# Convolution recast as uniform 32×32 PE tiles, with row loading moved from the sync queue to the scalar queue

A Trainium2 kernel in raw Bass, reviewed for correctness before it was run.

## The reference

~~~python
import numpy as np
import jax
import jax.numpy as jnp
def _softmax(x, axis=-1):
    return jax.nn.softmax(x, axis=axis)
def _gelu(x):
    return jax.nn.gelu(x, approximate=True)
def _silu(x):
    return jax.nn.silu(x)
def _sigmoid(x):
    return jax.nn.sigmoid(x)
def _layernorm(x, axis=-1, eps=1e-5):
    m = jnp.mean(x, axis=axis, keepdims=True)
    v = jnp.var(x, axis=axis, keepdims=True)
    return (x - m) / jnp.sqrt(v + eps)
def _scatter_add(tgt, idx, src, axis=0):
    return tgt.at[idx].add(src)
def _segment_sum(src, seg, n):
    return jax.ops.segment_sum(src, seg, n)
kernel_name = 'mk_conv_preact_d2_conv_nchw8_71512b'
def setup_inputs(seed: int = 0):
    np.random.seed(seed)
    _w = jnp.asarray
    def _rec_inputs():
        import jax
        import jax.numpy as jnp
        _gk = jax.random.key(seed)
        x = -9.629e-05 + 1 * jax.random.normal(jax.random.fold_in(_gk, 1), (8, 8, 1024, 1024), jnp.float32)
        return x
    x = _rec_inputs()
    def _L0_conv_setup():
        import jax, jax.numpy as jnp
        import numpy as np
        import math
        B, C_IN, C_OUT = (32, 8, 8)
        H, W = (1024, 1024)
        KH, KW = (3, 3)
        STRIDE = 1
        PAD = 1
        key = jax.random.key(seed)
        k1, k2, k3 = jax.random.split(key, 3)
        stdv = math.sqrt(1.0 / (C_IN * KH * KW))
        x = jax.random.normal(k1, (B, C_IN, H, W), dtype=jnp.float32)
        weight = jax.random.uniform(k2, (C_OUT, C_IN, KH, KW), dtype=jnp.float32, minval=-stdv, maxval=stdv)
        bias = jax.random.uniform(k3, (C_OUT,), dtype=jnp.float32, minval=-stdv, maxval=stdv)
        return {'input': x, 'weight': weight, 'bias': bias}
    _L0_conv_all = _L0_conv_setup()
    _L0_conv_in = {k: v for k, v in _L0_conv_all.items() if k in ('weight', 'bias', )}
    del _L0_conv_all
    def _L1_conv_setup():
        import jax, jax.numpy as jnp
        import numpy as np
        key = jax.random.key(seed)
        k1, k2, k3 = jax.random.split(key, 3)
        x = jax.random.normal(k1, (16, 8, 1024, 1024), dtype=jnp.float32)
        weight = jax.random.normal(k2, (8, 8, 3, 3), dtype=jnp.float32) * 0.1
        bias = jax.random.normal(k3, (8,), dtype=jnp.float32) * 0.1
        return {'x': x, 'weight': weight, 'bias': bias}
    _L1_conv_all = _L1_conv_setup()
    _L1_conv_in = {k: v for k, v in _L1_conv_all.items() if k in ('weight', 'bias', )}
    del _L1_conv_all
    return {
        "x": x,
        "L0_conv_weight": _L0_conv_in["weight"],
        "L0_conv_bias": _L0_conv_in["bias"],
        "L1_conv_weight": _L1_conv_in["weight"],
        "L1_conv_bias": _L1_conv_in["bias"],
    }
def reference(x, L0_conv_weight, L0_conv_bias, L1_conv_weight, L1_conv_bias):
    import jax
    import jax.numpy as jnp
    def _L0_conv_ref(input, weight, bias):
        import jax, jax.numpy as jnp
        import numpy as np
        import math
        B, C_IN, C_OUT = (32, 8, 8)
        H, W = (1024, 1024)
        KH, KW = (3, 3)
        STRIDE = 1
        PAD = 1
        out = jax.lax.conv_general_dilated(input, weight, window_strides=(STRIDE, STRIDE), padding=[(PAD, PAD), (PAD, PAD)], dimension_numbers=('NCHW', 'OIHW', 'NCHW'))
        return out + bias[None, :, None, None]
    def _L1_conv_ref(x, weight, bias):
        import jax, jax.numpy as jnp
        import numpy as np
        out = jax.lax.conv_general_dilated(x, weight, window_strides=(1, 1), padding=((1, 1), (1, 1)), dimension_numbers=('NCHW', 'OIHW', 'NCHW'))
        return out + bias[None, :, None, None]
    def _gn(v, G=4, eps=1e-5):
        B_, C_, H_, W_ = v.shape
        g = v.reshape(B_, G, C_ // G, H_, W_)
        m = jnp.mean(g, axis=(2, 3, 4), keepdims=True)
        s = jnp.var(g, axis=(2, 3, 4), keepdims=True)
        return ((g - m) / jnp.sqrt(s + eps)).reshape(v.shape)
    def _ln_c(v, eps=1e-6):
        m = jnp.mean(v, axis=1, keepdims=True)
        s = jnp.var(v, axis=1, keepdims=True)
        return (v - m) / jnp.sqrt(s + eps)
    def _ln_t(v, eps=1e-5):
        m = jnp.mean(v, axis=-1, keepdims=True)
        s = jnp.var(v, axis=-1, keepdims=True)
        return (v - m) / jnp.sqrt(s + eps)
    def _to_tokens(v):
        B_, C_, H_, W_ = v.shape
        return v.reshape(B_, C_, H_ * W_).transpose(0, 2, 1)
    def _from_tokens(t, like):
        B_, C_, H_, W_ = like.shape
        return t.transpose(0, 2, 1).reshape(B_, C_, H_, W_)
    x = x + _L0_conv_ref(_gn(x), L0_conv_weight, L0_conv_bias)
    x = x + _L1_conv_ref(_gn(x), L1_conv_weight, L1_conv_bias)
    return x
_drawn_inputs = setup_inputs
def setup_inputs(seed=0):
    import zlib
    import numpy as np
    out = dict(_drawn_inputs(seed))
    spreads = {}
    factors = {}
    for name, (base, spread) in spreads.items():
        noise = np.random.default_rng([zlib.crc32(name.encode()), seed]).standard_normal(out[name].shape)
        drawn = base * np.exp(spread * noise) if base else spread * noise
        out[name] = jnp.asarray(drawn.astype(out[name].dtype))
    for name, factor in factors.items():
        out[name] = (out[name] * factor).astype(out[name].dtype)
    return out
~~~

## The kernel before

This version passed the check below.

~~~python
from contextlib import ExitStack
import concourse.bass as bass
from concourse import mybir
F32 = mybir.dt.float32
ALU = mybir.AluOpType
ACT = mybir.ActivationFunctionType
AX_X = mybir.AxisListType.X
P = 128
CH = 8
IMAGES = 8
SIDE = 1024
GROUPS = 4
GROUP_CH = CH // GROUPS
GROUP_SIZE = GROUP_CH * SIDE * SIDE
EPS = 1e-5
BANK = 512
KW = 3
ROWS = P // CH
HALF = P // 2
TILE = P // 4
BLOCKS = SIDE // ROWS
UNITS = BLOCKS // 2
TRIP = 4
TRIPS = UNITS // TRIP
SLOTS = 2 * TRIP
LAST_SLOT = SLOTS - 1
PASSES = 2 * IMAGES
WHOLE, SPLIT = range(2)
HALVES = SIDE // BANK
RING = 4
EVICTS = 3
FREE = 6
STAT_ROWS = 256
STATS = CH * SIDE // STAT_ROWS
STAT_SLOTS = 4
STAT_PARTS = STAT_ROWS * SIDE // P // BANK
PER_GROUP = STATS * STAT_PARTS // GROUPS
MID_PARTS = UNITS * 2 * HALVES
STAT_UNITS = sorted(list(range(0, 60, 2)) + [31, 33])
STAT_AHEAD = 2
assert len(STAT_UNITS) == STATS
MEETS_WHOLE = ((2, 0, 0, 2), (3, 0, 1, 1), (4, 0, 2, 0), (5, 1, 3, 0), (6, 2, 3, 0), (7, 3, 3, 0))
MEETS_MAIN = ((0, 0, 2, 0), (1, 1, 3, 0), (2, 2, 3, 0), (3, 3, 3, 0))
MEETS_ABOVE = ((2, 0, 0, 2), (3, 0, 1, 1))
BANDS = 2 * 2 * (len(MEETS_WHOLE) + len(MEETS_MAIN) + len(MEETS_ABOVE))
def stat_at(g):
    return [i for i in range(STATS) if STAT_UNITS[i] == g]
def conv_preact_blocks(nc: bass.Bass, x: bass.AP, taps: bass.AP, bias_in: bass.AP,
                       group_sums: bass.AP, out: bass.AP):
    mid = nc.dram_tensor("mid_dram", (IMAGES, SIDE * CH, SIDE), F32).ap()
    x_rows = x.rearrange("n c h w -> (n c h) w")
    x_by_row = x.rearrange("n c h w -> h n c w")
    out_by_row = out.rearrange("n c h w -> h n c w")
    with ExitStack() as ctx:
        def sb(name, shape, dt=F32):
            return ctx.enter_context(nc.sbuf_tensor(name, shape, dt))
        def sem(name):
            return ctx.enter_context(nc.semaphore(name))
        x_tile = sb("x_tile", [P, SLOTS, SIDE + 2])
        out_tile = sb("out_tile", [P, RING, 2, SIDE])
        stat_tile = sb("stat_tile", [P, STAT_SLOTS, STAT_PARTS * BANK])
        head = sb("head", [P, SIDE])
        pad_row = sb("pad_row", [P, SIDE])
        zeros = sb("zeros", [P, SIDE])
        one = sb("one", [P, TILE])
        ones = sb("ones", [P, SLOTS, 2])
        band = sb("band", [P, 2, 2, KW, TILE])
        ident = sb("ident", [P, 2, TILE])
        is_first = sb("is_first", [P, 1])
        is_above = sb("is_above", [P, 1])
        same_group = sb("same_group", [P, P])
        bias_col = sb("bias_col", [P, 2])
        own_group = sb("own_group", [P, GROUPS])
        mid_group = sb("mid_group", [P, GROUPS])
        average = sb("average", [P, P])
        wts = sb("wts", [P, 2, KW, TILE])
        plain = sb("plain", [P, KW, TILE])
        bias = sb("bias", [P, 1])
        bn_x = sb("bn_x", [P, STATS * STAT_PARTS, 6])
        bn_mid = sb("bn_mid", [P, MID_PARTS, 6])
        mv_x = sb("mv_x", [P, GROUPS, 2])
        mv_mid = sb("mv_mid", [P, 2])
        share = sb("share", [P, GROUPS])
        mean = sb("mean", [P, GROUPS])
        shift = sb("shift", [P, GROUPS])
        var = sb("var", [P, GROUPS])
        root = sb("root", [P, GROUPS])
        rstd = sb("rstd", [P, GROUPS])
        newton = sb("newton", [P, GROUPS])
        picked = sb("picked", [P, 2, GROUPS])
        own_mean = sb("own_mean", [P, 1])
        own_rstd = sb("own_rstd", [P, 1])
        taken = sb("taken", [P, 1])
        above = sb("above", [P, 1])
        conv = ctx.enter_context(nc.psum_tensor("conv", [P, 2, 2, SIDE], F32))
        setup_loaded = sem("setup_loaded")
        SETUP = 16 * (BANDS + 2)
        bands_zeroed = sem("bands_zeroed")
        constants = sem("constants")
        CONSTANTS = 1 + 6 + 2 + 2
        rows_loaded = [sem(f"rows_loaded{s}") for s in range(SLOTS)]
        head_loaded, last_pad_loaded = sem("head_loaded"), sem("last_pad_loaded")
        stored = [sem(f"stored{s}") for s in range(RING)]
        stat_loaded = [sem(f"stat_loaded{s}") for s in range(STAT_SLOTS)]
        stat_used = sem("stat_used")
        unit_begun, results_seen = sem("unit_begun"), sem("results_seen")
        sums_begun, rows_wanted = sem("sums_begun"), sem("rows_wanted")
        half_added, conv_done = sem("half_added"), sem("conv_done")
        evicted, mid_taken = sem("evicted"), sem("mid_taken")
        mean_share, mean_summed = sem("mean_share"), sem("mean_summed")
        var_share, var_summed, var_read = sem("var_share"), sem("var_summed"), sem("var_read")
        root_done = sem("root_done")
        mean_known, pad_row_filled = sem("mean_known"), sem("pad_row_filled")
        taken_known, bias_summed = sem("taken_known"), sem("bias_summed")
        pads_written, wts_ready = sem("pads_written"), sem("wts_ready")
        chain = sem("chain")
        def units_through(n, g):
            return 2 * UNITS * n + (g + 1)
        def blocks_through(n, g):
            return 16 * (2 * TRIPS * n + (g // TRIP + 1))
        def stores_before(n, g):
            return 32 * (2 * UNITS // RING * n + g // RING)
        def evicts_through(n, g, parts):
            return EVICTS * 2 * UNITS * n + (EVICTS * g + parts + FREE)
        block = ctx.enter_context(nc.Block())
        @block.sync
        def _(sp):
            def load_stat(n, i, used):
                s = i % STAT_SLOTS
                if used is not None:
                    sp.wait_ge(stat_used, used)
                    sp.sem_inc(rows_wanted)
                sp.dma_start(stat_tile[:, s],
                             x_rows[bass.ds((n * STATS + i) * STAT_ROWS, STAT_ROWS), :]
                             .rearrange("(p a) w -> p (a w)", p=P)).then_inc(stat_loaded[s], 16)
            def rows_of(layer, n, first, rows):
                if layer == 0:
                    return x_by_row[first:first + rows, bass.ds(n, 1)].rearrange("r n c w -> r (n c) w")
                return mid[bass.ds(n, 1), CH * first:CH * (first + rows), :] \
                    .rearrange("n a w -> (n a) w")
            def load_block(layer, n, b):
                first = ROWS * b + 1
                rows = ROWS - 1 if b == BLOCKS - 1 else ROWS
                sp.dma_start(x_tile[0:CH * rows, b % SLOTS, 1:SIDE + 1],
                             rows_of(layer, n, first, rows)).then_inc(rows_loaded[b % SLOTS], 16)
            def load_head(layer, n):
                sp.dma_start(head[P - CH:P, :], rows_of(layer, n, 0, 1)).then_inc(head_loaded, 16)
            def load_last_pad(layer, n):
                sp.wait_ge(pad_row_filled, 2 * n + (layer + 1))
                sp.sem_inc(rows_wanted)
                sp.dma_start(x_tile[P - CH:P, LAST_SLOT, 1:SIDE + 1], pad_row[0:CH, :]) \
                    .then_inc(last_pad_loaded, 16)
            def image(n, last_image):
                for g in range(2 * UNITS):
                    layer, u = divmod(g, UNITS)
                    if not last_image:
                        for i in stat_at(g):
                            load_stat(n + 1, i, STATS * n + (STATS + i + 1 - STAT_SLOTS))
                    sp.wait_ge(conv_done, units_through(n, g))
                    sp.sem_inc(rows_wanted)
                    if g == UNITS:
                        for s in range(RING):
                            sp.wait_ge(stored[s], stores_before(n, UNITS + s))
                            sp.sem_inc(rows_wanted)
                    if g == UNITS - TRIP:
                        for s in range(RING):
                            sp.wait_ge(stored[s], stores_before(n, UNITS - TRIP - RING + s))
                            sp.sem_inc(rows_wanted)
                    if u == 0:
                        if layer == 0:
                            sp.wait_ge(stored[0], stores_before(n, RING))
                            sp.sem_inc(rows_wanted)
                            load_head(1, n)
                        elif not last_image:
                            load_head(0, n + 1)
                    def load(to, of):
                        at = g + to
                        if at // UNITS < 2:
                            load_block(at // UNITS, n, 2 * (at % UNITS) + of)
                        elif not last_image:
                            load_block(0, n + 1, 2 * (at % UNITS) + of)
                    if (g + TRIP - 1) % UNITS == UNITS - 1:
                        load_last_pad(layer, n)
                        load(TRIP, 0)
                        sp.wait_ge(last_pad_loaded, 32 * n + 16 * (layer + 1))
                        sp.sem_inc(rows_wanted)
                        load(TRIP - 1, 1)
                    else:
                        load(TRIP - 1, 1)
                        load(TRIP, 0)
            for i in range(STAT_SLOTS):
                load_stat(0, i, None)
            for i in range(STAT_SLOTS, STATS):
                load_stat(0, i, i + 1 - STAT_SLOTS)
                if i == STATS - STAT_SLOTS:
                    load_head(0, 0)
                    for b in range(LAST_SLOT):
                        load_block(0, 0, b)
            with sp.Fori(0, IMAGES - 1) as n:
                image(n, False)
            image(IMAGES - 1, True)
            for s in range(RING):
                sp.wait_ge(stored[s], stores_before(IMAGES - 1, 2 * UNITS + s))
                sp.sem_inc(rows_wanted)
        @block.gpsimd
        def _(pool):
            pool.memset(ident[:, :, :], 0.0)
            pool.memset(is_first[:, :], 0.0)
            pool.memset(is_above[:, :], 0.0)
            pool.memset(average[:, :], 1.0 / P)
            pool.memset(one[:, :], 1.0).then_inc(constants, 1)
            made = [1]
            def alone(instruction):
                made[0] += 1
                instruction.then_inc(constants, 1)
                pool.wait_ge(constants, made[0])
            pool.wait_ge(constants, 1)
            for h in range(2):
                part = slice(HALF * h, HALF * (h + 1))
                alone(pool.affine_select(ident[part, WHOLE], one[part, :], [[-1, TILE]],
                                         ALU.is_equal, 0.0, -3 * CH, 1))
                for q, moved in ((2 * h, CH), (2 * h + 1, -3 * CH)):
                    part = slice(TILE * q, TILE * (q + 1))
                    alone(pool.affine_select(ident[part, SPLIT], one[part, :], [[-1, TILE]],
                                             ALU.is_equal, 0.0, moved, 1))
            part = slice(P - TILE, P)
            alone(pool.affine_select(is_first[part, :], one[part, 0:1], [[0, 1]],
                                     ALU.is_ge, 0.0, -3 * CH, 1))
            alone(pool.affine_select(is_above[part, :], one[part, 0:1], [[0, 1]],
                                     ALU.is_ge, 0.0, 3 * CH - 1, -1))
            pool.wait_ge(setup_loaded, SETUP)
            alone(pool.tensor_scalar(own_group[:, :], same_group[:, 0:CH:GROUP_CH],
                                     float(ROWS * GROUP_CH), 0.0, ALU.mult, ALU.add))
            alone(pool.tensor_scalar(mid_group[:, :], same_group[:, 0:CH:GROUP_CH],
                                     float(ROWS * GROUP_CH * GROUPS), 0.0, ALU.mult, ALU.add))
            def store(n, g, i):
                layer, u = divmod(g, UNITS)
                row = ROWS * (2 * u + i)
                if layer == 0:
                    to = mid[bass.ds(n, 1), CH * row:CH * (row + ROWS), :].rearrange("n a w -> (n a) w")
                else:
                    to = out_by_row[row:row + ROWS, bass.ds(n, 1)].rearrange("r n c w -> r (n c) w")
                pool.wait_ge(evicted, evicts_through(n, g, EVICTS if i else 1))
                pool.sem_inc(results_seen)
                pool.dma_start(to, out_tile[:, g % RING, i]).then_inc(stored[g % RING], 16)
            with pool.Fori(0, IMAGES) as n:
                for g in range(2 * UNITS):
                    if g % UNITS == 0:
                        pool.wait_ge(mean_known, 2 * n + (g // UNITS + 1))
                        pool.sem_inc(results_seen)
                        pool.tensor_scalar(pad_row[0:CH, :], zeros[0:CH, :], own_mean[0:CH, 0:1],
                                           None, ALU.add).then_inc(pad_row_filled, 1)
                    for i in range(2):
                        store(n, g, i)
        @block.scalar
        def _(act):
            act.dma_start(bias_col[:, :], bias_in).then_inc(setup_loaded, 16)
            act.dma_start(same_group[:, :], group_sums[:, 0, :]).then_inc(setup_loaded, 16)
            act.sem_inc(evicted, FREE)
            act.wait_ge(bands_zeroed, 1)
            def load_taps(layer, kind, start, met):
                r, lo, hi, tap = met
                act.dma_start(band[start + CH * r:start + CH * (r + 1), layer, kind, :,
                                   CH * lo:CH * (hi + 1)],
                              taps[layer, :, :, CH * tap:CH * (tap + hi - lo + 1)]) \
                   .then_inc(setup_loaded, 16)
            for layer in range(2):
                for h in range(2):
                    for met in MEETS_WHOLE:
                        load_taps(layer, WHOLE, HALF * h, met)
                    for met in MEETS_MAIN:
                        load_taps(layer, SPLIT, HALF * h, met)
                    for met in MEETS_ABOVE:
                        load_taps(layer, SPLIT, HALF * h + TILE, met)
            def evict(n, g, first_image):
                layer, u = divmod(g, UNITS)
                slot, parity = g % RING, g % 2
                act.wait_ge(conv_done, units_through(n, g))
                if g >= RING or not first_image:
                    act.wait_ge(stored[slot], stores_before(n, g))
                if layer == 0 and u >= RING:
                    act.wait_ge(mid_taken, UNITS * n + (u - RING + 1))
                if layer == 1 and u < RING:
                    act.wait_ge(mid_taken, UNITS * n + (UNITS + u - RING + 1))
                act.activation(out_tile[:, slot, 0], conv[:, parity, 0], ACT.Identity,
                               bias=bias[:, 0:1]).then_inc(evicted, 1)
                act.activation(out_tile[HALF:P, slot, 1], conv[0:HALF, parity, 1], ACT.Identity,
                               bias=bias[0:HALF, 0:1]).then_inc(evicted, 1)
                act.activation(out_tile[0:HALF, slot, 1], conv[HALF:P, parity, 1], ACT.Identity,
                               bias=bias[HALF:P, 0:1]).then_inc(evicted, 1)
            def image(n, first_image):
                for layer in range(2):
                    act.wait_ge(var_read, 2 * n + (layer + 1))
                    act.activation(root[:, :], var[:, :], ACT.Sqrt).then_inc(root_done, 1)
                    act.wait_ge(wts_ready, 2 * n + (layer + 1))
                    for u in range(UNITS):
                        evict(n, layer * UNITS + u, first_image)
            image(0, True)
            with act.Fori(1, IMAGES) as n:
                image(n, False)
        @block.tensor
        def _(pe):
            def sums(p):
                pe.wait_ge(evicted, EVICTS * UNITS * p + (FREE - EVICTS))
                pe.wait_ge(mean_share, p + 1)
                pe.sem_inc(unit_begun)
                nc.tensor.matmul(conv[:, 0, 0, 0:GROUPS], average[:, :], share[:, :], start=True,
                                 stop=True).then_inc(mean_summed, 1)
                pe.wait_ge(var_share, p + 1)
                pe.sem_inc(unit_begun)
                nc.tensor.matmul(conv[:, 0, 0, 0:GROUPS], average[:, :], share[:, :], start=True,
                                 stop=True).then_inc(var_summed, 1)
                pe.wait_ge(taken_known, p + 1)
                pe.sem_inc(unit_begun)
                for j in range(P // TILE):
                    for kw in range(KW):
                        last = nc.tensor.matmul(
                            conv[TILE * j:TILE * (j + 1), 0, 0, GROUPS:GROUPS + 1],
                            plain[0:HALF, kw], taken[0:HALF, :],
                            start=(kw == 0), stop=(kw == KW - 1))
                last.then_inc(bias_summed, 1)
            def rows_of(first, rows, slot, c, kw):
                at = c * BANK + kw
                return x_tile[first:first + rows, slot, at:at + BANK]
            def columns_of(parity, i, quarter, c):
                column = TILE * ((quarter + 2 * i) % 4)
                return conv[column:column + TILE, parity, i, c * BANK:(c + 1) * BANK]
            def whole(parity, j, c, kw):
                for i in range(2):
                    for h in range(2):
                        part = slice(HALF * h, HALF * (h + 1))
                        nc.tensor.matmul(columns_of(parity, i, 2 * h + 1, c), wts[part, WHOLE, kw],
                                         rows_of(HALF * h, HALF, 2 * j + i, c, kw),
                                         start=(kw == 0), stop=(kw == KW - 1))
            def split(parity, j, c, kw):
                first, end = c == 0 and kw == 0, c == 1 and kw == KW - 1
                for i in range(2):
                    slot = 2 * j + i
                    for h in range(2):
                        part = slice(HALF * h, HALF * h + TILE)
                        nc.tensor.matmul(columns_of(parity, i, 2 * h, c), wts[part, SPLIT, kw],
                                         rows_of(HALF * h, TILE, slot, c, kw), start=first, stop=end)
                        q = 1 if h else 3
                        part = slice(TILE * q, TILE * (q + 1))
                        above = slot if h else (slot - 1) % SLOTS
                        last = nc.tensor.matmul(columns_of(parity, i, 2 * h, 1 - c),
                                                wts[part, SPLIT, kw],
                                                rows_of(TILE * q, TILE, above, 1 - c, kw),
                                                start=first, stop=end)
                return last
            def convolve(p, t, j):
                parity = j % 2
                for i in range(2):
                    pe.wait_ge(rows_loaded[2 * j + i], 16 * (TRIPS * p + t) + 16)
                pe.wait_ge(evicted, EVICTS * (UNITS * p + TRIP * t) + (EVICTS * (j - 1) + FREE))
                pe.sem_inc(unit_begun)
                whole(parity, j, 0, 0)
                split(parity, j, 0, 0)
                whole(parity, j, 0, 1)
                split(parity, j, 0, 1)
                whole(parity, j, 0, 2)
                split(parity, j, 0, 2).then_inc(half_added, 1)
                whole(parity, j, 1, 0)
                pe.wait_ge(half_added, UNITS * p + TRIP * t + (j + 1))
                pe.sem_inc(unit_begun)
                split(parity, j, 1, 0)
                whole(parity, j, 1, 1)
                split(parity, j, 1, 1)
                whole(parity, j, 1, 2)
                last = split(parity, j, 1, 2)
                last.then_inc(conv_done, 1)
            pe.wait_ge(setup_loaded, SETUP)
            pe.wait_ge(constants, CONSTANTS)
            with pe.Fori(0, PASSES) as p:
                sums(p)
                pe.wait_ge(pads_written, p + 1)
                pe.wait_ge(wts_ready, p + 1)
                pe.sem_inc(unit_begun)
                with pe.Fori(0, TRIPS) as t:
                    for j in range(TRIP):
                        convolve(p, t, j)
        @block.vector
        def _(dve):
            AT_START, FOR_IMAGE = 1, 26
            begun, steps = [0], [0]
            def after_all(instruction):
                steps[0] += 1
                return instruction.then_inc(chain, 1)
            def wait_for_all():
                dve.wait_ge(chain, begun[0] + steps[0])
            def take_x(n, i, turn):
                s = i % STAT_SLOTS
                dve.wait_ge(stat_loaded[s], 16 * (n * (STATS // STAT_SLOTS) + turn))
                for q in range(STAT_PARTS):
                    last = dve.bn_stats(bn_x[:, i * STAT_PARTS + q, :],
                                        stat_tile[:, s, q * BANK:(q + 1) * BANK])
                last.then_inc(stat_used, 1)
            def take_mid(n, u):
                for i in range(2):
                    dve.wait_ge(evicted, evicts_through(n, u, EVICTS if i else 1))
                    for h in range(HALVES):
                        last = dve.bn_stats(bn_mid[:, (2 * u + i) * HALVES + h, :],
                                            out_tile[:, u % RING, i, h * BANK:(h + 1) * BANK])
                last.then_inc(mid_taken, 1)
            def mean_shares(layer):
                if layer == 0:
                    for g in range(GROUPS):
                        last = dve.bn_aggr(mv_x[:, g, :],
                                           bn_x[:, g * PER_GROUP:(g + 1) * PER_GROUP, :]
                                           .rearrange("p a b -> p (a b)"))
                    after_all(last)
                    wait_for_all()
                    dve.tensor_copy(share[:, :], mv_x[:, :, 0]).then_inc(mean_share, 1)
                else:
                    after_all(dve.bn_aggr(mv_mid[:, :], bn_mid[:, :, :].rearrange("p a b -> p (a b)")))
                    wait_for_all()
                    dve.tensor_scalar(share[:, :], mid_group[:, :], mv_mid[:, 0:1], None, ALU.mult) \
                       .then_inc(mean_share, 1)
            def var_shares(p, layer):
                dve.wait_ge(mean_summed, p + 1)
                after_all(dve.tensor_copy(mean[:, :], conv[:, 0, 0, 0:GROUPS]))
                wait_for_all()
                if layer == 0:
                    after_all(dve.tensor_tensor(shift[:, :], mv_x[:, :, 0], mean[:, :], ALU.subtract))
                else:
                    after_all(dve.tensor_scalar(shift[:, :], mean[:, :], mv_mid[:, 0:1], None,
                                                ALU.subtract))
                wait_for_all()
                after_all(dve.tensor_tensor(shift[:, :], shift[:, :], shift[:, :], ALU.mult))
                wait_for_all()
                if layer == 0:
                    dve.tensor_tensor(share[:, :], shift[:, :], mv_x[:, :, 1], ALU.add) \
                       .then_inc(var_share, 1)
                else:
                    dve.scalar_tensor_tensor(share[:, :], shift[:, :], mv_mid[:, 1:2],
                                             mid_group[:, :], ALU.add, ALU.mult) \
                       .then_inc(var_share, 1)
            def variance(p):
                dve.wait_ge(var_summed, p + 1)
                dve.tensor_scalar(var[:, :], conv[:, 0, 0, 0:GROUPS], EPS, None, ALU.add) \
                   .then_inc(var_read, 1)
            def make_weights(p, layer):
                dve.tensor_tensor(picked[:, 0], own_group[:, :], mean[:, :], ALU.mult)
                dve.wait_ge(root_done, p + 1)
                after_all(dve.reciprocal(rstd[:, :], root[:, :]))
                wait_for_all()
                dve.tensor_reduce(own_mean[:, :], picked[:, 0], AX_X, ALU.add).then_inc(mean_known, 1)
                after_all(dve.tensor_tensor(newton[:, :], rstd[:, :], rstd[:, :], ALU.mult))
                wait_for_all()
                after_all(dve.tensor_tensor(newton[:, :], newton[:, :], var[:, :], ALU.mult))
                wait_for_all()
                dve.tensor_scalar(taken[:, :], own_mean[:, :], -1.0, None, ALU.mult)
                after_all(dve.tensor_scalar(newton[:, :], newton[:, :], -0.5, 1.5, ALU.mult, ALU.add))
                wait_for_all()
                after_all(dve.tensor_tensor(rstd[:, :], rstd[:, :], newton[:, :], ALU.mult))
                wait_for_all()
                after_all(dve.tensor_tensor(picked[:, 1], own_group[:, :], rstd[:, :], ALU.mult))
                wait_for_all()
                after_all(dve.tensor_reduce(own_rstd[:, :], picked[:, 1], AX_X, ALU.add))
                wait_for_all()
                dve.tensor_scalar(plain[:, :, :], band[:, layer, WHOLE], own_rstd[:, 0:1], None,
                                  ALU.mult).then_inc(taken_known, 1)
                after_all(dve.tensor_scalar(wts[:, :, :, :], band[:, layer], own_rstd[:, 0:1], None,
                                            ALU.mult))
                wait_for_all()
                dve.tensor_tensor(wts[:, :, 1], wts[:, :, 1], ident[:, :], ALU.add)
            def write_pads(p):
                part = slice(P - TILE, P)
                dve.tensor_tensor(above[:, :], own_mean[:, :], is_above[:, :], ALU.mult)
                dve.tensor_scalar(x_tile[:, :, 0:SIDE + 2:SIDE + 1], ones[:, :, :],
                                  own_mean[:, 0:1], None, ALU.mult)
                after_all(dve.engine_nop())
                wait_for_all()
                dve.wait_ge(head_loaded, 16 * (p + 1))
                dve.tensor_scalar(x_tile[part, LAST_SLOT, 1:SIDE + 1], head[part, :],
                                  is_first[part, 0:1], above[part, 0:1], ALU.mult, ALU.add) \
                   .then_inc(pads_written, 1)
            def make_bias(p, layer):
                dve.wait_ge(bias_summed, p + 1)
                dve.tensor_scalar(bias[:, :], conv[:, 0, 0, GROUPS:GROUPS + 1],
                                  bias_col[:, layer:layer + 1], None, ALU.add).then_inc(wts_ready, 1)
            def sums_of(n, layer):
                p = 2 * n + layer
                mean_shares(layer)
                var_shares(p, layer)
                variance(p)
                make_weights(p, layer)
                write_pads(p)
                make_bias(p, layer)
            def image(n, last_image):
                begun[0] = FOR_IMAGE * n + AT_START
                steps[0] = 0
                dve.wait_ge(stat_used, STATS * n + STATS)
                dve.sem_inc(sums_begun)
                sums_of(n, 0)
                for g in range(2 * UNITS):
                    if g == UNITS:
                        dve.wait_ge(mid_taken, UNITS * n + UNITS)
                        dve.sem_inc(sums_begun)
                        sums_of(n, 1)
                    if g < UNITS:
                        take_mid(n, g)
                    if not last_image:
                        for i in stat_at(g - STAT_AHEAD):
                            take_x(n + 1, i, i // STAT_SLOTS + 1)
                assert steps[0] == FOR_IMAGE, steps
            after_all(dve.memset(band[:, :, :, :, :], 0.0))
            wait_for_all()
            dve.engine_nop().then_inc(bands_zeroed, 1)
            dve.memset(head[:, :], 0.0)
            dve.memset(zeros[:, :], 0.0)
            dve.memset(ones[:, :, :], 1.0)
            with dve.Fori(0, STATS // STAT_SLOTS) as k:
                for s in range(STAT_SLOTS):
                    dve.wait_ge(stat_loaded[s], 16 * (k + 1))
                    for q in range(STAT_PARTS):
                        last = dve.bn_stats(
                            bn_x[:, bass.ds(k * (STAT_SLOTS * STAT_PARTS) + (s * STAT_PARTS + q), 1), :]
                            .rearrange("p a b -> p (a b)"),
                            stat_tile[:, s, q * BANK:(q + 1) * BANK])
                    last.then_inc(stat_used, 1)
            dve.wait_ge(setup_loaded, SETUP)
            dve.wait_ge(constants, CONSTANTS)
            with dve.Fori(0, IMAGES - 1) as n:
                image(n, False)
            image(IMAGES - 1, True)
def _taps(weight, np):
    return np.transpose(np.asarray(weight)[:, :, ::-1, :], (1, 3, 2, 0)).reshape(CH, KW, -1)
def _group_sums(np):
    channel, row = np.arange(P) % CH, np.arange(P) // CH
    same = (channel[:, None] // GROUP_CH) == (channel[None, :] // GROUP_CH)
    inner = (row >= 1) & (row <= ROWS - 2)
    parts = (same / (ROWS * GROUP_CH), same * inner[:, None] / GROUP_SIZE,
             same * (row == 0)[:, None] / GROUP_SIZE,
             same * (row == ROWS - 1)[:, None] / GROUP_SIZE)
    return np.ascontiguousarray(np.stack(parts, axis=1), dtype=np.float32)
def kernel(x, L0_conv_weight, L0_conv_bias, L1_conv_weight, L1_conv_bias):
    import numpy as np
    import concourse.bacc as bacc
    from concourse.bass_utils import run_bass_kernel_spmd
    biases = np.stack([np.asarray(L0_conv_bias), np.asarray(L1_conv_bias)], axis=1)
    arrays = {
        "x_dram": np.ascontiguousarray(x),
        "taps_dram": np.ascontiguousarray(np.stack([_taps(L0_conv_weight, np),
                                                    _taps(L1_conv_weight, np)])),
        "bias_dram": np.ascontiguousarray(np.tile(biases, (ROWS, 1))),
        "group_sums_dram": _group_sums(np),
    }
    nc = bacc.Bacc("TRN2", target_bir_lowering=False, num_devices=1)
    args = [nc.dram_tensor(name, a.shape, mybir.dt.from_np(a.dtype), kind="ExternalInput").ap()
            for name, a in arrays.items()]
    out = nc.dram_tensor("out_dram", (IMAGES, CH, SIDE, SIDE), F32, kind="ExternalOutput").ap()
    conv_preact_blocks(nc, *args, out)
    result = run_bass_kernel_spmd(nc, [arrays], core_ids=[0])
    return result.results[0]["out_dram"]
~~~

## The change

The convolution drops its mixed scheme of 64-row and 32-row matmuls. Every four-row output quarter is now built from one 32-partition MAIN tile and one 32-partition ABOVE tile, so all sixteen 32×32 positions of the PE array are used. The scalar engine issues the block, head and last-pad loads right after it evicts the unit whose slots became free. The sync queue is left with the statistics loads, paced by `conv_done`.

~~~diff
--- before.py
+++ after.py
@@ -24,9 +24,10 @@
 TRIPS = UNITS // TRIP
 SLOTS = 2 * TRIP
 LAST_SLOT = SLOTS - 1
 PASSES = 2 * IMAGES
-WHOLE, SPLIT = range(2)
+MAIN, ABOVE = range(2)
+QUARTERS = P // TILE
 HALVES = SIDE // BANK
 RING = 4
 EVICTS = 3
 FREE = 6
@@ -38,12 +39,10 @@
 MID_PARTS = UNITS * 2 * HALVES
 STAT_UNITS = sorted(list(range(0, 60, 2)) + [31, 33])
 STAT_AHEAD = 2
 assert len(STAT_UNITS) == STATS
-MEETS_WHOLE = ((2, 0, 0, 2), (3, 0, 1, 1), (4, 0, 2, 0), (5, 1, 3, 0), (6, 2, 3, 0), (7, 3, 3, 0))
-MEETS_MAIN = ((0, 0, 2, 0), (1, 1, 3, 0), (2, 2, 3, 0), (3, 3, 3, 0))
-MEETS_ABOVE = ((2, 0, 0, 2), (3, 0, 1, 1))
-BANDS = 2 * 2 * (len(MEETS_WHOLE) + len(MEETS_MAIN) + len(MEETS_ABOVE))
+MEETS = (((0, 0, 2, 0), (1, 1, 3, 0), (2, 2, 3, 0), (3, 3, 3, 0)), ((2, 0, 0, 2), (3, 0, 1, 1)))
+BANDS = 2 * QUARTERS * sum(len(m) for m in MEETS)
 def stat_at(g):
     return [i for i in range(STATS) if STAT_UNITS[i] == g]
 def conv_preact_blocks(nc: bass.Bass, x: bass.AP, taps: bass.AP, bias_in: bass.AP,
                        group_sums: bass.AP, out: bass.AP):
@@ -73,9 +72,9 @@
         own_group = sb("own_group", [P, GROUPS])
         mid_group = sb("mid_group", [P, GROUPS])
         average = sb("average", [P, P])
         wts = sb("wts", [P, 2, KW, TILE])
-        plain = sb("plain", [P, KW, TILE])
+        plain = sb("plain", [P, 2, KW, TILE])
         bias = sb("bias", [P, 1])
         bn_x = sb("bn_x", [P, STATS * STAT_PARTS, 6])
         bn_mid = sb("bn_mid", [P, MID_PARTS, 6])
         mv_x = sb("mv_x", [P, GROUPS, 2])
@@ -96,16 +95,17 @@
         setup_loaded = sem("setup_loaded")
         SETUP = 16 * (BANDS + 2)
         bands_zeroed = sem("bands_zeroed")
         constants = sem("constants")
-        CONSTANTS = 1 + 6 + 2 + 2
+        CONSTANTS = 1 + 2 * QUARTERS + 2 + 2
         rows_loaded = [sem(f"rows_loaded{s}") for s in range(SLOTS)]
         head_loaded, last_pad_loaded = sem("head_loaded"), sem("last_pad_loaded")
         stored = [sem(f"stored{s}") for s in range(RING)]
         stat_loaded = [sem(f"stat_loaded{s}") for s in range(STAT_SLOTS)]
         stat_used = sem("stat_used")
         unit_begun, results_seen = sem("unit_begun"), sem("results_seen")
-        sums_begun, rows_wanted = sem("sums_begun"), sem("rows_wanted")
+        sums_begun = sem("sums_begun")
+        rows_wanted, rows_asked = sem("rows_wanted"), sem("rows_asked")
         half_added, conv_done = sem("half_added"), sem("conv_done")
         evicted, mid_taken = sem("evicted"), sem("mid_taken")
         mean_share, mean_summed = sem("mean_share"), sem("mean_summed")
         var_share, var_summed, var_read = sem("var_share"), sem("var_summed"), sem("var_read")
@@ -132,77 +132,22 @@
                     sp.sem_inc(rows_wanted)
                 sp.dma_start(stat_tile[:, s],
                              x_rows[bass.ds((n * STATS + i) * STAT_ROWS, STAT_ROWS), :]
                              .rearrange("(p a) w -> p (a w)", p=P)).then_inc(stat_loaded[s], 16)
-            def rows_of(layer, n, first, rows):
-                if layer == 0:
-                    return x_by_row[first:first + rows, bass.ds(n, 1)].rearrange("r n c w -> r (n c) w")
-                return mid[bass.ds(n, 1), CH * first:CH * (first + rows), :] \
-                    .rearrange("n a w -> (n a) w")
-            def load_block(layer, n, b):
-                first = ROWS * b + 1
-                rows = ROWS - 1 if b == BLOCKS - 1 else ROWS
-                sp.dma_start(x_tile[0:CH * rows, b % SLOTS, 1:SIDE + 1],
-                             rows_of(layer, n, first, rows)).then_inc(rows_loaded[b % SLOTS], 16)
-            def load_head(layer, n):
-                sp.dma_start(head[P - CH:P, :], rows_of(layer, n, 0, 1)).then_inc(head_loaded, 16)
-            def load_last_pad(layer, n):
-                sp.wait_ge(pad_row_filled, 2 * n + (layer + 1))
-                sp.sem_inc(rows_wanted)
-                sp.dma_start(x_tile[P - CH:P, LAST_SLOT, 1:SIDE + 1], pad_row[0:CH, :]) \
-                    .then_inc(last_pad_loaded, 16)
-            def image(n, last_image):
-                for g in range(2 * UNITS):
-                    layer, u = divmod(g, UNITS)
-                    if not last_image:
-                        for i in stat_at(g):
-                            load_stat(n + 1, i, STATS * n + (STATS + i + 1 - STAT_SLOTS))
-                    sp.wait_ge(conv_done, units_through(n, g))
+            def image(n):
+                for i in range(STATS):
+                    sp.wait_ge(conv_done, units_through(n, STAT_UNITS[i] - 1) if STAT_UNITS[i] else
+                               2 * UNITS * n + 1)
                     sp.sem_inc(rows_wanted)
-                    if g == UNITS:
-                        for s in range(RING):
-                            sp.wait_ge(stored[s], stores_before(n, UNITS + s))
-                            sp.sem_inc(rows_wanted)
-                    if g == UNITS - TRIP:
-                        for s in range(RING):
-                            sp.wait_ge(stored[s], stores_before(n, UNITS - TRIP - RING + s))
-                            sp.sem_inc(rows_wanted)
-                    if u == 0:
-                        if layer == 0:
-                            sp.wait_ge(stored[0], stores_before(n, RING))
-                            sp.sem_inc(rows_wanted)
-                            load_head(1, n)
-                        elif not last_image:
-                            load_head(0, n + 1)
-                    def load(to, of):
-                        at = g + to
-                        if at // UNITS < 2:
-                            load_block(at // UNITS, n, 2 * (at % UNITS) + of)
-                        elif not last_image:
-                            load_block(0, n + 1, 2 * (at % UNITS) + of)
-                    if (g + TRIP - 1) % UNITS == UNITS - 1:
-                        load_last_pad(layer, n)
-                        load(TRIP, 0)
-                        sp.wait_ge(last_pad_loaded, 32 * n + 16 * (layer + 1))
-                        sp.sem_inc(rows_wanted)
-                        load(TRIP - 1, 1)
-                    else:
-                        load(TRIP - 1, 1)
-                        load(TRIP, 0)
+                    load_stat(n + 1, i, STATS * n + (STATS + i + 1 - STAT_SLOTS))
             for i in range(STAT_SLOTS):
                 load_stat(0, i, None)
             for i in range(STAT_SLOTS, STATS):
                 load_stat(0, i, i + 1 - STAT_SLOTS)
-                if i == STATS - STAT_SLOTS:
-                    load_head(0, 0)
-                    for b in range(LAST_SLOT):
-                        load_block(0, 0, b)
             with sp.Fori(0, IMAGES - 1) as n:
-                image(n, False)
-            image(IMAGES - 1, True)
+                image(n)
             for s in range(RING):
                 sp.wait_ge(stored[s], stores_before(IMAGES - 1, 2 * UNITS + s))
-                sp.sem_inc(rows_wanted)
         @block.gpsimd
         def _(pool):
             pool.memset(ident[:, :, :], 0.0)
             pool.memset(is_first[:, :], 0.0)
@@ -214,15 +159,12 @@
                 made[0] += 1
                 instruction.then_inc(constants, 1)
                 pool.wait_ge(constants, made[0])
             pool.wait_ge(constants, 1)
-            for h in range(2):
-                part = slice(HALF * h, HALF * (h + 1))
-                alone(pool.affine_select(ident[part, WHOLE], one[part, :], [[-1, TILE]],
-                                         ALU.is_equal, 0.0, -3 * CH, 1))
-                for q, moved in ((2 * h, CH), (2 * h + 1, -3 * CH)):
-                    part = slice(TILE * q, TILE * (q + 1))
-                    alone(pool.affine_select(ident[part, SPLIT], one[part, :], [[-1, TILE]],
+            for q in range(QUARTERS):
+                part = slice(TILE * q, TILE * (q + 1))
+                for kind, moved in ((MAIN, CH), (ABOVE, -3 * CH)):
+                    alone(pool.affine_select(ident[part, kind], one[part, :], [[-1, TILE]],
                                              ALU.is_equal, 0.0, moved, 1))
             part = slice(P - TILE, P)
             alone(pool.affine_select(is_first[part, :], one[part, 0:1], [[0, 1]],
                                      ALU.is_ge, 0.0, -3 * CH, 1))
@@ -264,16 +206,61 @@
                                    CH * lo:CH * (hi + 1)],
                               taps[layer, :, :, CH * tap:CH * (tap + hi - lo + 1)]) \
                    .then_inc(setup_loaded, 16)
             for layer in range(2):
-                for h in range(2):
-                    for met in MEETS_WHOLE:
-                        load_taps(layer, WHOLE, HALF * h, met)
-                    for met in MEETS_MAIN:
-                        load_taps(layer, SPLIT, HALF * h, met)
-                    for met in MEETS_ABOVE:
-                        load_taps(layer, SPLIT, HALF * h + TILE, met)
-            def evict(n, g, first_image):
+                for q in range(QUARTERS):
+                    for kind in (MAIN, ABOVE):
+                        for met in MEETS[kind]:
+                            load_taps(layer, kind, TILE * q, met)
+            def rows_of(layer, n, first, rows):
+                if layer == 0:
+                    return x_by_row[first:first + rows, bass.ds(n, 1)].rearrange("r n c w -> r (n c) w")
+                return mid[bass.ds(n, 1), CH * first:CH * (first + rows), :] \
+                    .rearrange("n a w -> (n a) w")
+            def load_block(layer, n, b):
+                first = ROWS * b + 1
+                rows = ROWS - 1 if b == BLOCKS - 1 else ROWS
+                act.dma_start(x_tile[0:CH * rows, b % SLOTS, 1:SIDE + 1],
+                             rows_of(layer, n, first, rows)).then_inc(rows_loaded[b % SLOTS], 16)
+            def load_head(layer, n):
+                act.dma_start(head[P - CH:P, :], rows_of(layer, n, 0, 1)).then_inc(head_loaded, 16)
+            def load_last_pad(layer, n):
+                act.wait_ge(pad_row_filled, 2 * n + (layer + 1))
+                act.sem_inc(rows_asked)
+                act.dma_start(x_tile[P - CH:P, LAST_SLOT, 1:SIDE + 1], pad_row[0:CH, :]) \
+                    .then_inc(last_pad_loaded, 16)
+            def load_next(n, g, last_image):
+                layer, u = divmod(g, UNITS)
+                if g == UNITS:
+                    for s in range(RING):
+                        act.wait_ge(stored[s], stores_before(n, UNITS + s))
+                        act.sem_inc(rows_asked)
+                if g == UNITS - TRIP:
+                    for s in range(RING):
+                        act.wait_ge(stored[s], stores_before(n, UNITS - TRIP - RING + s))
+                        act.sem_inc(rows_asked)
+                if layer == 1 and u == 0 and not last_image:
+                    load_head(0, n + 1)
+                if layer == 0 and u == RING:
+                    act.wait_ge(stored[0], stores_before(n, RING))
+                    act.sem_inc(rows_asked)
+                    load_head(1, n)
+                def load(to, of):
+                    at = g + to
+                    if at // UNITS < 2:
+                        load_block(at // UNITS, n, 2 * (at % UNITS) + of)
+                    elif not last_image:
+                        load_block(0, n + 1, 2 * (at % UNITS) + of)
+                if (g + TRIP - 1) % UNITS == UNITS - 1:
+                    load_last_pad(layer, n)
+                    load(TRIP, 0)
+                    act.wait_ge(last_pad_loaded, 32 * n + 16 * (layer + 1))
+                    act.sem_inc(rows_asked)
+                    load(TRIP - 1, 1)
+                else:
+                    load(TRIP - 1, 1)
+                    load(TRIP, 0)
+            def evict(n, g, first_image, last_image):
                 layer, u = divmod(g, UNITS)
                 slot, parity = g % RING, g % 2
                 act.wait_ge(conv_done, units_through(n, g))
                 if g >= RING or not first_image:
@@ -287,18 +274,23 @@
                 act.activation(out_tile[HALF:P, slot, 1], conv[0:HALF, parity, 1], ACT.Identity,
                                bias=bias[0:HALF, 0:1]).then_inc(evicted, 1)
                 act.activation(out_tile[0:HALF, slot, 1], conv[HALF:P, parity, 1], ACT.Identity,
                                bias=bias[HALF:P, 0:1]).then_inc(evicted, 1)
-            def image(n, first_image):
+                load_next(n, g, last_image)
+            def image(n, first_image=False, last_image=False):
                 for layer in range(2):
                     act.wait_ge(var_read, 2 * n + (layer + 1))
                     act.activation(root[:, :], var[:, :], ACT.Sqrt).then_inc(root_done, 1)
                     act.wait_ge(wts_ready, 2 * n + (layer + 1))
                     for u in range(UNITS):
-                        evict(n, layer * UNITS + u, first_image)
-            image(0, True)
-            with act.Fori(1, IMAGES) as n:
-                image(n, False)
+                        evict(n, layer * UNITS + u, first_image, last_image)
+            load_head(0, 0)
+            for b in range(LAST_SLOT):
+                load_block(0, 0, b)
+            image(0, first_image=True)
+            with act.Fori(1, IMAGES - 1) as n:
+                image(n)
+            image(IMAGES - 1, last_image=True)
         @block.tensor
         def _(pe):
             def sums(p):
                 pe.wait_ge(evicted, EVICTS * UNITS * p + (FREE - EVICTS))
@@ -311,64 +303,51 @@
                 nc.tensor.matmul(conv[:, 0, 0, 0:GROUPS], average[:, :], share[:, :], start=True,
                                  stop=True).then_inc(var_summed, 1)
                 pe.wait_ge(taken_known, p + 1)
                 pe.sem_inc(unit_begun)
-                for j in range(P // TILE):
-                    for kw in range(KW):
-                        last = nc.tensor.matmul(
-                            conv[TILE * j:TILE * (j + 1), 0, 0, GROUPS:GROUPS + 1],
-                            plain[0:HALF, kw], taken[0:HALF, :],
-                            start=(kw == 0), stop=(kw == KW - 1))
+                for j in range(QUARTERS):
+                    for kind in (MAIN, ABOVE):
+                        for kw in range(KW):
+                            last = nc.tensor.matmul(
+                                conv[TILE * j:TILE * (j + 1), 0, 0, GROUPS:GROUPS + 1],
+                                plain[0:TILE, kind, kw], taken[0:TILE, :],
+                                start=(kind == MAIN and kw == 0), stop=(kind == ABOVE and kw == KW - 1))
                 last.then_inc(bias_summed, 1)
             def rows_of(first, rows, slot, c, kw):
                 at = c * BANK + kw
                 return x_tile[first:first + rows, slot, at:at + BANK]
             def columns_of(parity, i, quarter, c):
                 column = TILE * ((quarter + 2 * i) % 4)
                 return conv[column:column + TILE, parity, i, c * BANK:(c + 1) * BANK]
-            def whole(parity, j, c, kw):
-                for i in range(2):
-                    for h in range(2):
-                        part = slice(HALF * h, HALF * (h + 1))
-                        nc.tensor.matmul(columns_of(parity, i, 2 * h + 1, c), wts[part, WHOLE, kw],
-                                         rows_of(HALF * h, HALF, 2 * j + i, c, kw),
-                                         start=(kw == 0), stop=(kw == KW - 1))
-            def split(parity, j, c, kw):
+            def add(parity, j, c, kw):
                 first, end = c == 0 and kw == 0, c == 1 and kw == KW - 1
                 for i in range(2):
                     slot = 2 * j + i
-                    for h in range(2):
-                        part = slice(HALF * h, HALF * h + TILE)
-                        nc.tensor.matmul(columns_of(parity, i, 2 * h, c), wts[part, SPLIT, kw],
-                                         rows_of(HALF * h, TILE, slot, c, kw), start=first, stop=end)
-                        q = 1 if h else 3
+                    for q in range(QUARTERS):
                         part = slice(TILE * q, TILE * (q + 1))
-                        above = slot if h else (slot - 1) % SLOTS
-                        last = nc.tensor.matmul(columns_of(parity, i, 2 * h, 1 - c),
-                                                wts[part, SPLIT, kw],
-                                                rows_of(TILE * q, TILE, above, 1 - c, kw),
+                        nc.tensor.matmul(columns_of(parity, i, q, c), wts[part, MAIN, kw],
+                                         rows_of(TILE * q, TILE, slot, c, kw), start=first, stop=end)
+                    for q in range(QUARTERS):
+                        above = (q - 1) % QUARTERS
+                        part = slice(TILE * above, TILE * (above + 1))
+                        last = nc.tensor.matmul(columns_of(parity, i, q, 1 - c), wts[part, ABOVE, kw],
+                                                rows_of(TILE * above, TILE,
+                                                        slot if q else (slot - 1) % SLOTS, 1 - c, kw),
                                                 start=first, stop=end)
                 return last
             def convolve(p, t, j):
                 parity = j % 2
                 for i in range(2):
                     pe.wait_ge(rows_loaded[2 * j + i], 16 * (TRIPS * p + t) + 16)
                 pe.wait_ge(evicted, EVICTS * (UNITS * p + TRIP * t) + (EVICTS * (j - 1) + FREE))
                 pe.sem_inc(unit_begun)
-                whole(parity, j, 0, 0)
-                split(parity, j, 0, 0)
-                whole(parity, j, 0, 1)
-                split(parity, j, 0, 1)
-                whole(parity, j, 0, 2)
-                split(parity, j, 0, 2).then_inc(half_added, 1)
-                whole(parity, j, 1, 0)
+                for kw in range(KW):
+                    last = add(parity, j, 0, kw)
+                last.then_inc(half_added, 1)
                 pe.wait_ge(half_added, UNITS * p + TRIP * t + (j + 1))
                 pe.sem_inc(unit_begun)
-                split(parity, j, 1, 0)
-                whole(parity, j, 1, 1)
-                split(parity, j, 1, 1)
-                whole(parity, j, 1, 2)
-                last = split(parity, j, 1, 2)
+                for kw in range(KW):
+                    last = add(parity, j, 1, kw)
                 last.then_inc(conv_done, 1)
             pe.wait_ge(setup_loaded, SETUP)
             pe.wait_ge(constants, CONSTANTS)
             with pe.Fori(0, PASSES) as p:
@@ -457,9 +436,9 @@
                 after_all(dve.tensor_tensor(picked[:, 1], own_group[:, :], rstd[:, :], ALU.mult))
                 wait_for_all()
                 after_all(dve.tensor_reduce(own_rstd[:, :], picked[:, 1], AX_X, ALU.add))
                 wait_for_all()
-                dve.tensor_scalar(plain[:, :, :], band[:, layer, WHOLE], own_rstd[:, 0:1], None,
+                dve.tensor_scalar(plain[:, :, :, :], band[:, layer], own_rstd[:, 0:1], None,
                                   ALU.mult).then_inc(taken_known, 1)
                 after_all(dve.tensor_scalar(wts[:, :, :, :], band[:, layer], own_rstd[:, 0:1], None,
                                             ALU.mult))
                 wait_for_all()
@@ -503,12 +482,12 @@
                     if not last_image:
                         for i in stat_at(g - STAT_AHEAD):
                             take_x(n + 1, i, i // STAT_SLOTS + 1)
                 assert steps[0] == FOR_IMAGE, steps
+            dve.memset(head[:, :], 0.0)
             after_all(dve.memset(band[:, :, :, :, :], 0.0))
             wait_for_all()
             dve.engine_nop().then_inc(bands_zeroed, 1)
-            dve.memset(head[:, :], 0.0)
             dve.memset(zeros[:, :], 0.0)
             dve.memset(ones[:, :, :], 1.0)
             with dve.Fori(0, STATS // STAT_SLOTS) as k:
                 for s in range(STAT_SLOTS):
~~~

## The check

The check is the build for the chip, then a run in the instruction-level simulator with its race detector on. The run must end, and the outputs must be finite and agree with the reference within bounds. The ways it can end:

A. it passes
B. a data race: two accesses to the same memory (SBUF, PSUM or DRAM) that nothing orders, a PSUM bank conflict among them
C. a semaphore race: a wait that different increments can meet, or an increment or clear that is not ordered with a wait and can change what the wait sees
D. deadlock or hang: instructions wait on each other for ever, whether the build finds the cycle, the simulator stops, or the run times out
E. NaN or inf turns up in an output or on the way
F. wrong values: finite, but they differ from the reference by more than the check allows
G. a read of memory that was never written or still holds another tile's data, or an access out of bounds
H. the build refuses the kernel: no space, an operand or instruction that the hardware rules do not allow, or a check of the builder such as low-precision accumulation
I. the chip stops the program with an error

## The review, before the run

**Order of the new scalar-queue loads (least trusted).** `load_next` overwrites x_tile slots that PE has just read. After unit g it loads blocks 2g+7 and 2g+8, into slots (2g−1)%8 and 2g%8. Unit g is the last reader of block 2g−1 (its tile 3) and of block 2g, so `conv_done ≥ 64n+g+1` is the right condition.

The old SP code waited on `conv_done` directly before these loads. Now only `act.wait_ge(conv_done, ...)` inside `evict` guards them, with three activations in between.
- For g ≥ 4, or any later image, a `stored` wait (and often `mid_taken`) follows the `conv_done` wait.
- For units 0–3 of image 0, `conv_done` is the only wait in `evict`, directly before the activation. If it is folded into that activation and the sequencer runs on, the DMA of block 8 into slot 0 could race PE's reads. The Trainium skill (Advanced Engine Details) describes engine instructions queued with their waits while control instructions proceed.
- If waits bind the scalar stream in program order, the loads are safe.

**PSUM groups.** The bank is (parity, i, half) and the quadrant is (q+2i)%4.
- With c=0, MAIN opens half 0 from row tile q. ABOVE opens half 1 from row tile q−1.
- With c=1 the two swap and accumulate. Each bank × quadrant gets one `start` and six matmuls, with `stop` on the sixth.
- Within a group, the row tile feeding a quadrant changes only between c=0 and c=1. `pe.wait_ge(half_added, UNITS * p + TRIP * t + (j + 1))` now precedes every c=1 matmul.
- Simultaneous row tiles in one bank land in different quadrants, which the PSUM page of the Trainium skill reports as clean.
- Reuse by parity is held by `evicted ≥ 3(U−1)+6`, which means unit U−2 is evicted.

**Weights.** Outputs 0–3 each meet three rows:
- Output 0: MAIN r=0, ABOVE r=2,3.
- Output 1: MAIN r=0,1, ABOVE r=3.
- Output 2: MAIN r=0–2.
- Output 3: MAIN r=1–3.

Taps match the flipped kernel. The identity offsets (`CH` and `-3 * CH`) give residual row j from MAIN r=j−1, or from ABOVE r=3 for j=0. The bias sum covers MAIN and ABOVE of tile 0, hence all nine taps; `plain` is taken before the identity is added.

**Setup counts.** BANDS = 2·4·6 = 48, matching the `load_taps` calls, so SETUP = 800. CONSTANTS = 1+8+2+2 = 13, matching 12 `alone` calls plus the memset. `steps` is still 26 per image.

**head.** Its memset now precedes the band memset, so `bands_zeroed` covers it before `load_head(0, 0)`. DVE in-order completion is already relied on by the `engine_nop` in `write_pads`. Later head loads follow `conv_done` of a unit that needed `pads_written`. Counts of 16(p+1) match one load per pass.

**mid in DRAM.** At g=28, `stored ≥ 32(16n+6)` on all slots covers units 0–23; loads through g=31 need only units 0–3. At g=32 the wait of 32(16n+8) covers all 32 units. `load_head(1, n)` waits for unit 0's two stores.

**Last pad.** `pad_row_filled`, the pad DMA, the `last_pad_loaded` wait, then block 63: order preserved. Pool rewrites `pad_row` only after `mean_known`, which follows PE's last unit of the previous pass.

**Statistics.** The `stat_used` wait of 32n+29+i is unchanged and protects each slot. The `conv_done` waits rise monotonically and trail DVE's consumption point by three units, so no cycle forms.

**Deadlock.** Unit U needs loads issued after evictions U−4 and U−3; those need stores and `mid_taken` of older units. The wait at g=32 needs stores 28–31, which Pool issues before waiting for the next mean.

**bias reuse.** The Sqrt activation still follows eviction 31 on the scalar engine, so `root_done` keeps `make_bias` behind the last reader.

**Rest.** SBUF use is about 119 KiB per partition. Slot 7 partitions 96–127 are filled by `write_pads` before first use. `rows_asked` keeps each unwaited marker semaphore on one engine.

Chances: A 58%, B 27%, C 4%, D 3%, E 1%, F 3%, G 1%, H 2%, I 1%.

Forecast: A

## The result

The version passed the check. It also gave the right result on a Trainium2 chip.

## Why

The run shows that the version passes and that a Trainium2 chip also gave the right result. The explanation below comes from counting the code. No run with a part left out is shown.

**Slots of x_tile.** After unit g, `load_next` fetches blocks 2g+7 and 2g+8 into slots (2g−1)%8 and 2g%8. The last reader of both slots is unit g: it reads blocks 2g and 2g+1 as MAIN, and tile 3 of block 2g−1 as ABOVE. The guard is `act.wait_ge(conv_done, units_through(n, g))`, with value 64n+g+1, earlier in the same scalar stream. Loading one block further ahead would overwrite a slot that the next unit still reads.

The review's doubt was that this wait might hold back only the following activation and not the DMA. That would matter most for units 0–3 of image 0, where no `stored` or `mid_taken` wait follows it. The race detector found nothing there. What is printed does not show how the build encodes the wait.

**PSUM groups.** Each bank × quadrant receives six matmuls: three MAIN and three ABOVE, one kind in c=0 and the other in c=1. `first, end = c == 0 and kw == 0, c == 1 and kw == KW - 1` gives one start and one stop. Keeping the removed `whole` flag `start=(kw == 0)` would restart the group at c=1 and lose half of the sum.

**Row tiles.** Between c=0 and c=1 every quadrant changes the row tile that feeds it, from q to q−1 or back. `pe.wait_ge(half_added, UNITS * p + TRIP * t + (j + 1))` now stands before all c=1 matmuls. In the old code one c=1 `whole` call came before it. That was safe because those quadrants had their own groups, with nothing from another row tile. Leaving a first c=1 `add` ahead of the wait would remove the order between two row tiles writing one bank × quadrant.

**Arithmetic.** A quarter's first output row needs rows −1, 0 and +1, which are ABOVE r=2, ABOVE r=3 and MAIN r=0. `MEETS` encodes this. The identity offsets put residual row j at MAIN r=j−1, or at ABOVE r=3 for j=0. The bias sum now runs over both kinds of tile 0, so it still meets all nine taps.

**Counts.** BANDS is 2·4·6 = 48. The old formula also gave 48, so that count could not expose a slip. CONSTANTS had to change: 1+8+2+2 = 13. With the old 11, VectorE could have read `own_group` before Pool wrote it, since its increment is one of the last two.

**head.** The first head load now waits only for `bands_zeroed`. The head memset was therefore moved ahead of the band memset, whose completion is waited for before `bands_zeroed` is raised. The head memset has no increment of its own, so its order rests on VectorE finishing in program order. Left in its old place, it would have been unordered with the DMA.

**Second layer's input.** At g=28 the `stored` waits reach 32(16n+6), covering units 0–23. Loads issued through g=31 read rows up to 112, which belong to units 0–3. At g=32 the waits cover all 32 units.

**Progress.** At g=32 the scalar engine waits for the stores of units 28–31. Pool issues those before its own wait on `mean_known` for the second layer, so that wait closes no cycle through Pool.

## On a chip

A simulator pass alone leaves open how silicon treats several row tiles writing one PSUM bank at once: the Trainium skill's PSUM page quotes a vendor warning about it and reports errors measured for one bank × quadrant. Here the chip run gave the right result for different quadrants of one bank; its timing, whether such writes overlapped, and its behaviour under repeated runs are not shown.

## The review in hindsight

The forecast was right. The deciding step was matching each overwritten slot to its last reader: "Unit g is the last reader of block 2g−1 (its tile 3) and of block 2g, so `conv_done ≥ 64n+g+1` is the right condition." With that condition correct, the binding of the wait was the main doubt left. The review isolated it to units 0–3 of image 0 and left it open, giving B 27%. No printed line closed that doubt; the clean run settled it for this check.

One step leaned on more than its source says. "Simultaneous row tiles in one bank land in different quadrants, which the PSUM page of the Trainium skill reports as clean" borrows a measurement made between different engines. For two TensorE row tiles, that page quotes a warning about the whole bank and measures only the same bank × quadrant. Better support for the forecast stood in the old code: its two `whole` matmuls already sent rows 0–63 and 64–127 into different quadrants of one bank, and that version passed the check.

A smaller slip is that the statistics waits trail VectorE's consumption point "by three units"; for `STAT_UNITS[i]` equal to 0 it is two. Nothing depends on it.

## What to carry to other kernels

When loads move to another engine's queue, name the last reader of every buffer they overwrite, and find the wait in the new stream that covers it. When matmuls are retiled, check for each bank × quadrant that each accumulation group has one start, and that a wait or an explicit drain separates writes from different row tiles of one tiling mode. Recount every setup total, and check that initial memsets have completed before the signal that the new issuer waits for is raised. An unchanged total, such as 48 here, proves nothing by itself.
